# A change to a kernel

A Trainium2 kernel in Tile. Each change is traced through the code before it is run; then its result is given, and at the end why.

## The inputs

The reference program's inputs, by name, type and shape:

~~~text
L0_attn_x: float32 [16, 256, 128]
L0_attn_gamma: float32 [1, 1, 128]
L0_attn_beta: float32 [1, 1, 128]
L0_attn_w_qkv: float32 [128, 384]
L0_attn_w_out: float32 [128, 128]
L0_attn_b_out: float32 [128]
L0_ffn_gate_w: float32 [8, 128]
L0_ffn_w1: float32 [8, 128, 128]
L0_ffn_w2: float32 [8, 128, 128]
L0_ffn_w3: float32 [8, 128, 128]
L0_ffn_sw1: float32 [128, 128]
L0_ffn_sw2: float32 [128, 128]
L0_ffn_sw3: float32 [128, 128]
L0_ffn_expert_bias: float32 [8]
L1_attn_Wq: float32 [128, 1024]
L1_attn_Wk: float32 [128, 1024]
L1_attn_Wv: float32 [128, 1024]
L1_attn_Wo: float32 [1024, 128]
L1_attn_Kq: float32 [16, 64, 64]
L1_attn_Kk: float32 [16, 64, 64]
L1_ffn_Wqkv: float32 [6, 128, 3072]
L1_ffn_q_scale: float32 [6, 64]
L1_ffn_k_scale: float32 [6, 64]
L1_ffn_Wo: float32 [6, 1024, 128]
L1_ffn_ln_g: float32 [6, 128]
L1_ffn_ln_b: float32 [6, 128]
L1_ffn_W1: float32 [6, 128, 682]
L1_ffn_b1: float32 [6, 682]
L1_ffn_W2: float32 [6, 341, 128]
L1_ffn_b2: float32 [6, 128]
~~~

## The kernel

This version passes the check below. Parts that the changes do not touch are left out, as marked.

~~~python
import heapq
from contextlib import ExitStack
from functools import partial
from itertools import zip_longest
import concourse.bass as bass
import concourse.tile as tile
from concourse import mybir
from concourse._compat import with_exitstack
F32 = mybir.dt.float32
I32 = mybir.dt.int32
AF = mybir.ActivationFunctionType
ALU = mybir.AluOpType
AX = mybir.AxisListType
PSUM = bass.MemoryType.PSUM
P = 128
NSEQ = 16
SEQ = 256
TPS = SEQ // P
SPU = 2
NU = NSEQ // SPU
TPU = SPU * TPS
UT = SPU * SEQ
DEPTH = 6
HEADS = 16
DH = 64
WIN = 32
QB = 64
KB = QB + WIN
XW = WIN + SEQ + 1
NB = P // WIN
AHEAD = 3
NEXP = 8
INNER = HEADS * DH
DI = 341
FCH = [(0, 128), (128, 128), (256, 85)]
EPS = 1e-5
FEPS = 1e-12
class Buf:
    def __init__(self, kind):
        self.kind, self.left, self.t, self.slot = kind, 0, None, None
class Step:
    def __init__(self, eng, work, fn, after, takes, uses, rank, table, count):
        self.eng, self.work, self.fn, self.rank = eng, work, fn, rank
        self.count = count
        self.takes, self.uses, self.table = takes, uses, table
        self.next, self.wait = [], 0
        for b in (*takes, *uses):
            b.left += 1
        for s in after:
            s.next.append(self)
            self.wait += 1
class Plan:
    LAG = {"pe": 0.25, "act": 0.15, "dve": 0.12, "pool": 0.15, "sp": 2.0}
    SWITCH = 1.3
    BLOCK, SPAN = 256, 3.6
    def __init__(self, slots):
        self.slots, self.steps, self.tick = slots, [], 0
        self.free = {k: list(range(len(v))) for k, v in slots.items()}
    def step(self, eng, work, fn, after=(), takes=(), uses=(), rank=0, table=None, count=0):
        after = [a for a in after if a is not None]
        s = Step(eng, work, fn, after, takes, uses, rank, table, count)
        self.steps.append(s)
        return s
# ... lines 64 to 79 left out
    def _give(self, b):
        if b.kind != "bank":
            self.free[b.kind].append(b.slot)
            return
        p, h = b.slot
        half = self.free["half"]
        if (p, 1 - h) in half:
            half.remove((p, 1 - h))
            self.free["pair"].append(p)
        else:
            half.append(b.slot)
# ... lines 91 to 177 left out
    def _dense(self, s, now, past, events):
        room = self.BLOCK - s.count
        for t, c in reversed(past):
            room -= c
            if room < 0:
                wait = t + self.SPAN - s.work
                if wait > now + 1e-6:
                    self.unique -= 1
                    heapq.heappush(events, (wait, self.unique, None))
                    return True
                return False
        return False
    def _fits(self, kinds, k):
        want = kinds.count(k)
        if k == "bank":
            return want <= len(self.free["half"]) + 2 * len(self.free["pair"])
        return want <= len(self.free[k])
class Part:
    pass
def interleave(parts):
    for _ in zip_longest(*parts):
        pass
@with_exitstack
def tile_kernel(ctx: ExitStack, tc: tile.TileContext, a: dict, out: bass.AP):
    nc = tc.nc
    pe, act, dve, pool, sp = nc.tensor, nc.scalar, nc.vector, nc.gpsimd, nc.sync
    const = ctx.enter_context(tc.tile_pool(name="const", bufs=1))
    res = ctx.enter_context(tc.tile_pool(name="res", bufs=1))
    small = ctx.enter_context(tc.tile_pool(name="small", bufs=4))
    def load(pl, shape, src, name, **kw):
        t = pl.tile(shape, F32, name=name, tag=name, **kw)
        sp.dma_start(out=t, in_=src)
        return t
    def load_bc(pl, n, src, name, **kw):
        t = pl.tile([P, n], F32, name=name, tag=name, **kw)
        sp.dma_start(out=t, in_=src.partition_broadcast(P))
        return t
    ident = load(const, [P, P], a["c_ident"], "ident")
    nhalf = const.tile([P, 1], F32, name="nhalf")
    pool.memset(nhalf, -0.5)
    ones_mean = const.tile([P, P], F32, name="ones_mean")
    pool.memset(ones_mean, 1.0 / P)
    def bc(ap, shape, axis):
        return ap.unsqueeze(axis).to_broadcast(shape)
    def rsqrt(o, i, n):
        pool.tensor_tensor(o, i, nhalf.to_broadcast([P, n]), ALU.pow)
    def layernorm(dst, src, n):
        st = small.tile([P, n, 6], F32, name="ln_st", tag=f"ln_st{n}")
        mv = small.tile([P, n, 2], F32, name="ln_mv", tag=f"ln_mv{n}")
        ve = small.tile([P, n], F32, name="ln_ve", tag=f"ln_ve{n}")
        rs = small.tile([P, n], F32, name="ln_rs", tag=f"ln_rs{n}")
# ... lines 229 to 233 left out
        for j in range(n):
            dve.tensor_scalar(
                dst[:, j, :], src[:, j, :], mv[:, j, 0:1], rs[:, j : j + 1],
                ALU.subtract, ALU.mult,
            )
    def transpose4(ps, src, n):
        for j in range(n):
            pe.transpose(ps[:, j * P : (j + 1) * P], src[:, j, :], ident)
    def unit_dram(t, u):
        return t[u * SPU : (u + 1) * SPU].rearrange("s (t p) d -> p (s t) d", p=P)
    dr = ctx.enter_context(tc.tile_pool(name="dr", bufs=1, space=bass.MemoryType.DRAM))
    keep = [dr.tile([P, UT], F32, name=f"keep{u}", tag=f"keep{u}") for u in range(NU)]
    xs = [
        res.tile([P, SPU, XW], F32, name=f"xs{u}", tag=f"xs{u}") for u in range(NU)
    ]
    for u in range(NU):
        pool.memset(xs[u][:, :, 0 : WIN + 1], 0.0)
    wp = ctx.enter_context(tc.tile_pool(name="wp", bufs=1))
    def load_attn_weights(wp, i):
        w = {}
        w["qkv"] = wp.tile([P, 2 * INNER], F32, name="d_wqkv", tag="d_wqkv")
        sp.dma_start(out=w["qkv"], in_=a["L1_ffn_Wqkv"][i][:, : 2 * INNER])
        w["vo"] = wp.tile([P, HEADS, P], F32, name="d_wvo", tag="d_wvo")
        w["sc"] = load_bc(wp, 4 * DH, a["qk_scale"][i], "d_sc")
        return w
    def load_ffn_weights(wp, i):
        w = {}
        w["1"] = load(wp, [P, 2 * DI], a["L1_ffn_W1"][i], "d_w1")
        w["2"] = wp.tile([P, 3, P], F32, name="d_w2")
        sp.dma_start(
            out=w["2"][:, 0:2, :],
            in_=a["L1_ffn_W2"][i, 0:256].rearrange("(c p) d -> p c d", p=P),
        )
        sp.dma_start(out=w["2"][:85, 2, :], in_=a["L1_ffn_W2"][i, 256:DI])
        w["b"] = load(wp, [P, 9], a["d_bias"][i], "d_bias")
        return w
    abc = ctx.enter_context(ExitStack())
    xres = abc.enter_context(tc.tile_pool(name="xres", bufs=1))
    xu = [xres.tile([P, TPU, P], F32, name=f"xu{u}", tag=f"xu{u}") for u in range(NU)]
    with ExitStack() as st:
        wa = st.enter_context(tc.tile_pool(name="wa", bufs=1))
        sa = st.enter_context(tc.tile_pool(name="sa", bufs=2))
        pa = st.enter_context(tc.tile_pool(name="pa", bufs=8, space=PSUM))
        def ps():
            return pa.tile([P, 512], F32, name="pa_t", tag="pa")
        xin = []
        def load_x(u):
            t = sa.tile([P, TPU, P], F32, name="xin", bufs=3)
            sp.dma_start(out=t, in_=unit_dram(a["L0_attn_x"], u))
            xin.append(t)
# ... lines 284 to 291 left out
        for u in range(NU):
# ... lines 293 to 295 left out
            xn = sa.tile([P, TPU, P], F32, name="a_xn")
# ... lines 297 to 299 left out
            xnT = sa.tile([P, UT], F32, name="a_xnT")
            act.activation(xnT, pt, AF.Identity, bias=gb[:, 1:2], scale=gb[:, 0:1])
            pk = ps()
            pe.matmul(pk, lhsT=wqkv[:, P : 2 * P], rhs=xnT, start=True, stop=True)
            mk = small.tile([P, SPU], F32, name="a_mk")
# ... lines 305 to 307 left out
            ek = sa.tile([P, UT], F32, name="a_ek")
            sk = small.tile([P, SPU], F32, name="a_sk")
            for s in range(SPU):
                c = slice(s * SEQ, (s + 1) * SEQ)
                act.activation(
                    ek[:, c], pk[:, c], AF.Exp, bias=mk[:, s : s + 1],
                    accum_out=sk[:, s : s + 1],
                )
            rk = small.tile([P, SPU], F32, name="a_rk")
# ... lines 317 to 319 left out
            qT = sa.tile([P, UT], F32, name="a_qT")
# ... lines 321 to 327 left out
            v4 = sa.tile([P, TPU, P], F32, name="a_v4")
# ... lines 329 to 331 left out
            ek4 = sa.tile([P, TPU, P], F32, name="a_ek4")
            act.copy(ek4.rearrange("p j d -> p (j d)"), pe_k)
            pc = ps()
            cx = sa.tile([P, SPU, P], F32, name="a_cx")
# ... lines 336 to 342 left out
            for s in range(SPU):
                dve.scalar_tensor_tensor(
                    cx[:, s, :], pc[:, s * P : (s + 1) * P], rk[:, s : s + 1], bd,
                    ALU.mult, ALU.mult,
                )
            po = ps()
# ... lines 349 to 351 left out
            oT = sa.tile([P, UT], F32, name="a_oT")
# ... lines 353 to 359 left out
            y4 = sa.tile([P, TPU, P], F32, name="a_y4")
            dve.tensor_tensor(
                y4, py.rearrange("p (j d) -> p j d", d=P), bc(bo, [P, TPU, P], 1), ALU.add
            )
            dve.scalar_tensor_tensor(y4, x4, 2.0, y4, ALU.mult, ALU.add)
            layernorm(xu[u], y4, TPU)
    with ExitStack() as st:
        wb = st.enter_context(tc.tile_pool(name="wb", bufs=1))
        sb = st.enter_context(tc.tile_pool(name="sb", bufs=3))
        pb = st.enter_context(tc.tile_pool(name="pb", bufs=8, space=PSUM))
        NE1 = NEXP + 1
        def ps():
            return pb.tile([P, 512], F32, name="pb_t", tag="pb")
# ... lines 373 to 378 left out
        for u in range(NU):
# ... lines 380 to 382 left out
            xt = sb.tile([P, UT], F32, name="b_xT")
# ... lines 384 to 390 left out
            sc = sb.tile([P, TPU, NEXP], F32, name="b_sc")
# ... lines 392 to 394 left out
            bs = sb.tile([P, TPU, NEXP], F32, name="b_bs")
            dve.tensor_tensor(bs, sc, bc(eb, [P, TPU, NEXP], 1), ALU.add)
            sh = [P, TPU, NEXP, NEXP]
            gt = sb.tile(sh, F32, name="b_gt")
            eq = sb.tile(sh, F32, name="b_eq")
            dve.tensor_tensor(gt, bc(bs, sh, 2), bc(bs, sh, 3), ALU.is_gt)
            dve.tensor_tensor(eq, bc(bs, sh, 2), bc(bs, sh, 3), ALU.is_equal)
            eqf = eq.rearrange("p j a b -> p j (a b)")
            dve.tensor_tensor(eqf, eqf, bc(lt, [P, TPU, NEXP * NEXP], 1), ALU.mult)
            dve.tensor_tensor(gt, gt, eq, ALU.add)
            rank = sb.tile([P, TPU, NEXP], F32, name="b_rank")
            dve.tensor_reduce(rank, gt, AX.X, ALU.add)
            s1 = sb.tile([P, TPU, NE1], F32, name="b_s1")
            pool.memset(s1[:, :, NEXP:NE1], 1.0)
            dve.scalar_tensor_tensor(
                s1[:, :, 0:NEXP], rank, 1.5, sc, ALU.is_lt, ALU.mult
            )
            s2 = sb.tile([P, TPU, NE1], F32, name="b_s2")
            dve.tensor_tensor(s2, s1, s1, ALU.mult)
            r4 = sb.tile([P, TPU, P], F32, name="b_r4")
            for j in range(TPU):
                py = ps()
                xj = xt[:, j * P : (j + 1) * P]
                for g in range(3):
# ... lines 419 to 426 left out
                    h = sb.tile([P, 3, P], F32, name="b_h")
                    for k in range(3):
                        e = e0 + k
                        act.activation(
                            h[:, k, :], p1[:, k * P : (k + 1) * P], AF.Silu,
                            scale=s1[:, j, e : e + 1],
                        )
                    for k in range(3):
                        e = e0 + k
                        dve.scalar_tensor_tensor(
                            h[:, k, :], p3[:, k * P : (k + 1) * P], s2[:, j, e : e + 1],
                            h[:, k, :], ALU.mult, ALU.mult,
                        )
                    ph = ps()
                    transpose4(ph, h, 3)
                    hT = sb.tile([P, 3 * P], F32, name="b_hT")
# ... lines 443 to 451 left out
    with ExitStack() as st:
        wc = st.enter_context(tc.tile_pool(name="wc", bufs=1))
        wf = {}
        for nm in ("q", "k"):
            wf[nm] = wc.tile([P, INNER], F32, name=f"c_wf{nm}", tag=f"c_wf{nm}")
        with ExitStack() as pre:
            sp_ = pre.enter_context(tc.tile_pool(name="c_pre", bufs=1))
            pp_ = pre.enter_context(tc.tile_pool(name="c_pps", bufs=2, space=PSUM))
            for nm in ("q", "k"):
                wT = load(sp_, [P, 8, P], a[f"c_w{nm}T"], f"c_w{nm}T")
                kb = sp_.tile([P, 8, P], F32, name=f"c_kb{nm}", tag=f"c_kb{nm}")
                pool.memset(kb, 0.0)
                for h2 in range(2):
                    sl = slice(h2 * DH, (h2 + 1) * DH)
                    sp.dma_start(out=kb[sl, :, sl], in_=a[f"c_K{nm}"][h2])
                for hf in range(2):
                    pw = pp_.tile([P, 512], F32, name="c_pw")
                    for c in range(4):
# ... lines 470 to 472 left out
                        )
                    act.copy(wf[nm][:, hf * 512 : (hf + 1) * 512], pw)
        wv = load(wc, [P, INNER], a["L1_attn_Wv"], "c_wv")
        wo = load(
# ... lines 477 to 479 left out
        sc_ = st.enter_context(tc.tile_pool(name="sc", bufs=2))
        pf_ = st.enter_context(tc.tile_pool(name="pf", bufs=2, space=PSUM))
        pt_ = st.enter_context(tc.tile_pool(name="pt", bufs=2, space=PSUM))
        po_ = st.enter_context(tc.tile_pool(name="po", bufs=1, space=PSUM))
        def ps2():
            return pf_.tile([P, 1024], F32, name="pf_t", tag="pf")
        def ps1():
            return pt_.tile([P, 512], F32, name="pt_t", tag="pt")
        def features(q):
            q.va = sc_.tile([P, TPS, HEADS, DH + 1], F32, name="c_va")
            pool.memset(q.va[:, :, :, DH : DH + 1], 1.0)
            q.fT = {}
            fs = [P, HEADS, DH]
            for t in range(TPS):
                xj = q.xt[:, (q.s * TPS + t) * P : (q.s * TPS + t + 1) * P]
# ... lines 495 to 499 left out
                for nm in ("q", "k"):
                    pf = ps2()
                    for hf in range(2):
                        c = slice(hf * 512, (hf + 1) * 512)
                        pe.matmul(pf[:, c], lhsT=xj, rhs=wf[nm][:, c], start=True, stop=True)
                    f3 = pf.rearrange("p (h f) -> p h f", f=DH)
                    mx = sc_.tile([P, HEADS], F32, name="c_mx")
                    mn = sc_.tile([P, HEADS], F32, name="c_mn")
                    dve.tensor_reduce(mx, f3, AX.X, ALU.max)
                    dve.tensor_reduce(mn, f3, AX.X, ALU.min)
                    e = sc_.tile([P, HEADS, 2, DH], F32, name="c_e")
                    dve.tensor_tensor(e[:, :, 0, :], f3, bc(mx, fs, 2), ALU.subtract)
                    dve.tensor_tensor(e[:, :, 1, :], bc(mn, fs, 2), f3, ALU.subtract)
                    ef = e.rearrange("p h g f -> p (h g f)")
                    act.activation(ef, ef, AF.Exp)
                    sm = sc_.tile([P, 2 * HEADS], F32, name="c_sm")
                    e3 = e.rearrange("p h g f -> p (h g) f")
                    dve.tensor_reduce(sm, e3, AX.X, ALU.add)
                    dve.reciprocal(sm, sm)
                    pool.tensor_tensor(e3, e3, bc(sm, [P, 2 * HEADS, DH], 2), ALU.mult)
                    for g in range(4):
                        if t == 0:
                            q.fT[nm, g] = sc_.tile(
                                [P, 4, SEQ], F32, name=f"c_fT{nm}{g}", tag=f"c_fT{nm}", bufs=8
                            )
                        pz = ps1()
                        for k in range(4):
                            pe.transpose(
                                pz[:, k * P : (k + 1) * P],
                                e[:, 4 * g + k, :, :].rearrange("p g f -> p (g f)"), ident,
                            )
                        dve.tensor_scalar(
                            q.fT[nm, g][:, :, t * P : (t + 1) * P],
                            pz.rearrange("p (h n) -> p h n", n=P), FEPS, None, ALU.max,
                        )
                    yield
        def combine(q):
            y = sc_.tile([P, TPS, HEADS, DH], F32, name="c_y", bufs=1)
            for g in range(4):
                po = po_.tile([P, 2, 512], F32, name="c_po")
                for k in range(4):
                    h = 4 * g + k
                    qf, kf = q.fT["q", g][:, k, :], q.fT["k", g][:, k, :]
                    pA = ps1()
                    pe.matmul(pA[:, 0:SEQ], lhsT=kf[:, 0:P], rhs=qf, start=True, stop=True)
                    pe.matmul(
                        pA[:, SEQ : SEQ + P], lhsT=kf[:, P:SEQ], rhs=qf[:, P:SEQ],
                        start=True, stop=True,
                    )
                    A = sc_.tile([P, 3 * P], F32, name="c_A", bufs=3)
                    dve.tensor_tensor(A, pA[:, : 3 * P], tri, ALU.mult)
                    c = slice(k * (DH + 1), (k + 1) * (DH + 1))
                    pe.matmul(
                        po[:, 0, c], lhsT=A[:, 0:P], rhs=q.va[:, 0, h, :],
                        start=True, stop=True,
                    )
                    pe.matmul(
                        po[:, 1, c], lhsT=A[:, P : 2 * P], rhs=q.va[:, 0, h, :],
                        start=True, stop=False,
                    )
                    pe.matmul(
                        po[:, 1, c], lhsT=A[:, 2 * P : 3 * P], rhs=q.va[:, 1, h, :],
                        start=False, stop=True,
                    )
                o4 = po[:, :, : 4 * (DH + 1)].rearrange("p t (k d) -> p t k d", d=DH + 1)
                z = sc_.tile([P, TPS, 4], F32, name="c_z")
                dve.tensor_scalar(z, o4[:, :, :, DH], FEPS, None, ALU.add)
                dve.reciprocal(z, z)
                dve.tensor_tensor(
                    y[:, :, 4 * g : 4 * g + 4, :], o4[:, :, :, 0:DH],
                    bc(z, [P, TPS, 4, DH], 3), ALU.mult,
                )
                yield
            for t in range(TPS):
                j = q.s * TPS + t
                yT = sc_.tile([P, 8, P], F32, name="c_yT")
                yt = y[:, t, :, :].rearrange("p h d -> p (h d)")
                for hf in range(2):
                    pz = ps1()
                    for k in range(4):
                        c = 4 * hf + k
                        pe.transpose(
                            pz[:, k * P : (k + 1) * P], yt[:, c * P : (c + 1) * P], ident
                        )
                    act.copy(yT[:, 4 * hf : 4 * hf + 4, :].rearrange("p c n -> p (c n)"), pz)
                pr = ps1()
                for c in range(8):
                    pe.matmul(
                        pr[:, :P], lhsT=yT[:, c, :], rhs=wo[:, c, :],
                        start=(c == 0), stop=(c == 7),
                    )
                dve.tensor_tensor(q.r4[:, j, :], pr[:, :P], xu[q.u][:, j, :], ALU.add)
            if q.s == SPU - 1:
                layernorm(xu[q.u], q.r4, TPU)
                px = ps1()
                transpose4(px, xu[q.u], TPU)
                for h2 in range(2):
                    hp = slice(h2 * DH, (h2 + 1) * DH)
                    act.copy(
                        xs[q.u][hp, :, WIN + h2 : WIN + h2 + SEQ],
                        px[hp, :].rearrange("p (s n) -> p s n", s=SPU),
                    )
                sp.dma_start(out=keep[q.u], in_=xu[q.u].rearrange("p j d -> p (j d)"))
            yield
        before = None
        for u in range(NU):
            px = ps1()
            transpose4(px, xu[u], TPU)
            xt = sc_.tile([P, UT], F32, name="c_xT")
            act.copy(xt, px)
            r4 = sc_.tile([P, TPU, P], F32, name="c_r4")
            for s in range(SPU):
                q = Part()
                q.u, q.s, q.xt, q.r4 = u, s, xt, r4
                interleave([features(q)] if before is None else [combine(before), features(q)])
                before = q
        interleave([combine(before)])
    abc.close()
    with ExitStack() as st:
        wps = [wp, st.enter_context(tc.tile_pool(name="wp2", bufs=1))]
        wps = [wp, st.enter_context(tc.tile_pool(name="wp2", bufs=1))]
        cd = st.enter_context(tc.tile_pool(name="cd", bufs=1))
        sd = st.enter_context(tc.tile_pool(name="sd", bufs=3))
        pp = st.enter_context(tc.tile_pool(name="pp", bufs=1, space=PSUM))
        def several(pl, n, shape, name):
            return [pl.tile(shape, F32, name=f"{name}{k}", tag=f"{name}{k}") for k in range(n)]
        win = cd.tile([P, TPS, 2 * WIN], F32, name="d_win")
        for b in range(NB):
            r = slice(b * WIN, (b + 1) * WIN)
            o = (b % 2) * WIN
            sp.dma_start(out=win[r], in_=a["c_win"][r, :, o : o + 2 * WIN])
        rope = load(cd, [P, 2, TPS, 2 * DH], a["c_rope"], "d_rope")
        hs = [P, HEADS, DH]
        slots = {
            "pair": several(pp, 4, [P, 1024], "pp"),
            "kT": several(cd, 2, [P, 8, WIN + SEQ], "d_kT"),
            "qT": several(cd, 3, [P, 8, P], "d_qT"),
            "xw": several(cd, 2, [P, TPS * NB, P], "d_xw"),
            "sq": several(cd, 2, hs, "d_sq"),
            "t1": several(cd, 4, hs, "d_t1"),
            "t2": several(cd, 2, hs, "d_t2"),
            "e": several(cd, 2, [P, 8, 2, 2 * WIN], "d_e"),
            "eT": several(cd, 2, [P, 8, P], "d_eT"),
            "zT": several(cd, 2, [P, SEQ // QB, HEADS, QB], "d_zT"),
            "wj": several(cd, 1, [P, 3, 512], "d_wj"),
            "xc": several(cd, 1, [P, TPU, P], "f_xc"),
            "xn": several(cd, 1, [P, UT], "f_xn"),
            "h": several(cd, 4, [P, UT], "f_h"),
        }
        for kT in slots["kT"]:
            pool.memset(kT[:, :, 0:WIN], 0.0)
        plan = Plan(slots)
        step = plan.step
        def heads(ap):
            return ap.rearrange("p (h d) -> p h d", d=DH)
        def swapped(ap):
            return ap.rearrange("p (h x d) -> p h x d", x=2, d=DH // 2)[:, :, ::-1, :]
        def inv_norm(x, n):
            dve.tensor_scalar(x, x, 1e-24, None, ALU.max)
            y = sd.tile([P, n], F32, name="d_ny")
            t = sd.tile([P, n], F32, name="d_nt")
            dve.tensor_scalar(
                y.bitcast(I32), x.bitcast(I32), -0.5, 1597463007.0, ALU.mult, ALU.add
            )
            for _ in range(3):
                dve.tensor_tensor(t, y, y, ALU.mult)
                dve.scalar_tensor_tensor(t, t, -0.5, x, ALU.mult, ALU.mult)
                dve.scalar_tensor_tensor(y, t, 1.5, y, ALU.add, ALU.mult)
            return y
        def projections(q, t):
            rank = q.rank + t
            xj = q.x[:, WIN + t * P : WIN + (t + 1) * P]
            o = Part()
            t1s, adds, reds = [], [], []
            def product(qk, pj):
                for hf in range(2):
                    c = qk * INNER + hf * 512
                    pe.matmul(
                        pj.t[:, hf * 512 : (hf + 1) * 512], lhsT=xj,
                        rhs=q.w["qkv"][:, c : c + 512], start=True, stop=True,
                    )
            def first(qk, pj, t1):
                cc = slice(qk * DH, (qk + 1) * DH)
                dve.tensor_tensor(
                    t1.t, heads(pj.t), bc(q.lay.tab[:, 0, t, cc], hs, 1), ALU.mult
                )
            def second(qk, pj, t2):
                cc = slice(qk * DH, (qk + 1) * DH)
                h4 = [P, HEADS, 2, DH // 2]
                dve.tensor_tensor(
                    t2.t.rearrange("p h (x d) -> p h x d", x=2), swapped(pj.t),
                    bc(q.lay.tab[:, 1, t, cc].rearrange("p (x d) -> p x d", x=2), h4, 1),
                    ALU.mult,
                )
            def squares(qk, sq):
                if qk == 0:
                    o.ss = sd.tile([P, 2, HEADS], F32, name="d_ss")
                dve.tensor_reduce(o.ss[:, qk, :], sq.t, AX.X, ALU.add)
            def norms():
                o.rn = inv_norm(o.ss.rearrange("p g h -> p (g h)"), 2 * HEADS)
            def scale(qk, t1):
                pool.tensor_tensor(
                    t1.t, t1.t, bc(o.rn[:, qk * HEADS : (qk + 1) * HEADS], hs, 2), ALU.mult
                )
            def turn(t1, pz):
                for c in range(8):
                    pe.transpose(
                        pz.t[:, c * P : (c + 1) * P],
                        t1.t[:, 2 * c : 2 * c + 2, :].rearrange("p h d -> p (h d)"), ident,
                    )
            def put(dst, off, pz):
                act.copy(
                    dst.t[:, :, off : off + P], pz.t.rearrange("p (c n) -> p c n", n=P)
                )
            for qk in range(2):
                pj, sq, t1, t2 = Buf("pair"), Buf("sq"), Buf("t1"), Buf("t2")
                mm = step(
                    "pe", 1.76, partial(product, qk, pj), [*q.ready, *q.loaded, q.gate(t)],
                    [pj, t1], rank=rank, count=8,
                )
                s = step(
                    "act", 0.97,
                    lambda sq=sq, pj=pj: act.activation(sq.t, heads(pj.t), AF.Square),
                    [mm], [sq], [pj], rank,
                )
                a1 = step("dve", 1.14, partial(first, qk, pj, t1), [mm, q.tabbed], [], [pj, t1], rank)
                a2 = step("dve", 1.14, partial(second, qk, pj, t2), [mm, q.tabbed], [t2], [pj], rank)
                reds.append(step("dve", 1.14, partial(squares, qk, sq), [s, *reds], [], [sq], rank))
                adds.append(
                    step(
                        "pool", 2.35,
                        lambda t1=t1, t2=t2: pool.tensor_tensor(t1.t, t1.t, t2.t, ALU.add),
                        [a1, a2], [], [t1, t2], rank,
                    )
                )
                t1s.append(t1)
            nm = step("dve", 2.5, norms, reds, rank=rank)
            if t == 0:
                q.kT = Buf("kT")
            qT = Buf("qT")
            o.done = []
            for qk in range(2):
                dst, off = (q.kT, WIN + t * P) if qk else (qT, 0)
                pz = Buf("pair")
                m = step("pool", 1.9, partial(scale, qk, t1s[qk]), [nm, adds[qk]], [], [t1s[qk]], rank)
                tn = step("pe", 0.88, partial(turn, t1s[qk], pz), [m], [pz], [t1s[qk]], rank, count=16)
                new = [dst] if (qk == 0 or t == 0) else []
                o.done.append(
                    step(
                        "act", 0.97, partial(put, dst, off, pz), [tn], new,
                        [pz] + ([] if new else [dst]), rank,
                    )
                )
            q.turned.append(o.done[1])
            o.qT = qT
            q.tiles.append(o)
        def windows(q):
            pz, rank = Buf("pair"), q.rank
            def spread():
                x = q.x
                src = bass.AP(x.tensor, x.offset, [x.ap[0], [WIN, TPS * NB], [0, 2], [1, 2 * WIN]])
                act.copy(
                    xd.t.rearrange("p h d -> p (h d)").rearrange(
                        "p (b a k) -> p b a k", a=2, k=2 * WIN
                    ),
                    src,
                )
            def turn():
                for b in range(TPS * NB):
                    pe.transpose(
                        pz.t[:, b * P : (b + 1) * P],
                        xd.t.rearrange("p h d -> p (h d)")[:, b * P : (b + 1) * P], ident,
                    )
            xd, q.xw = Buf("sq"), Buf("xw")
            begun = every[q.n - 1].soft[0] if q.n else None
            dp = step("act", 0.97, spread, [*q.ready, begun], [xd, q.xw, pz], [], rank)
            tn = step("pe", 0.88, turn, [dp], [], [xd, pz], rank, count=16)
            q.spread = step(
                "act", 0.97,
                lambda: act.copy(q.xw.t.rearrange("p b d -> p (b d)"), pz.t), [tn], [], [pz, q.xw], rank,
            )
        def attention(q, t):
            rank = q.rank + t
            o = q.tiles[t]
            qT, kT = o.qT, q.kT
            pS, e, eT = Buf("pair"), Buf("e"), Buf("eT")
            def scores(g):
                for c in (2 * g, 2 * g + 1):
                    for par in range(2):
                        r = slice(par * DH, (par + 1) * DH)
                        s0 = par * 512 + c * 2 * WIN
                        for b in range(NB):
                            k0 = t * P + b * WIN
                            pe.matmul(
                                pS.t[b * WIN : (b + 1) * WIN, s0 : s0 + 2 * WIN],
                                lhsT=qT.t[r, c, b * WIN : (b + 1) * WIN],
                                rhs=kT.t[r, c, k0 : k0 + 2 * WIN],
                                start=True, stop=True,
                            )
            def mask():
                dve.tensor_tensor(
                    e.t.rearrange("p c a k -> p a c k"),
                    pS.t.rearrange("p (a c k) -> p a c k", a=2, k=2 * WIN),
                    win[:, t, :].unsqueeze(1).unsqueeze(1).to_broadcast([P, 2, 8, 2 * WIN]),
                    ALU.add,
                )
            def each():
                return e.t.rearrange("p c a k -> p (c a) k")
            es = [P, HEADS, 2 * WIN]
            def top():
                o.m = sd.tile([P, HEADS], F32, name="d_m")
                dve.tensor_reduce(o.m, each(), AX.X, ALU.max)
            def below():
                pool.tensor_tensor(each(), each(), bc(o.m, es, 2), ALU.subtract)
            def exps():
                ef = e.t.rearrange("p c a k -> p (c a k)")
                act.activation(ef, ef, AF.Exp)
            def total():
                o.z = sd.tile([P, HEADS], F32, name="d_z")
                dve.tensor_reduce(o.z, each(), AX.X, ALU.add)
                dve.reciprocal(o.z, o.z)
            def divide():
                pool.tensor_tensor(each(), each(), bc(o.z, es, 2), ALU.mult)
            def turn(pz):
                for c in range(8):
                    pe.transpose(
                        pz.t[:, c * P : (c + 1) * P],
                        e.t[:, c, :, :].rearrange("p a k -> p (a k)"), ident,
                    )
            def mix(g, pz):
                for j in range(2):
                    b = 2 * g + j
                    for par in range(2):
                        r = slice(par * DH, (par + 1) * DH)
                        pe.matmul(
                            pz.t[:, par * 512 : (par + 1) * 512].rearrange(
                                "p (c n) -> p c n", n=QB
                            )[:, :, j * WIN : (j + 1) * WIN],
                            lhsT=q.xw.t[r, t * NB + b, :],
                            rhs=eT.t[r, :, b * WIN : (b + 1) * WIN], start=True, stop=True,
                        )
            def put(g, pz):
                act.copy(q.zT.t[:, 2 * t + g, :, :].rearrange("p h n -> p (h n)"), pz.t)
            sc = []
            for g in range(4):
                sc.append(
                    step(
                        "pe", 0.48, partial(scores, g), [o.done[0], *q.turned[: t + 1], *sc[-1:]],
                        [] if g else [pS], [qT, kT] + ([pS] if g else []), rank, count=64,
                    )
                )
            mk = step("dve", 1.15, mask, sc, [e], [pS], rank)
            tp = step("dve", 1.15, top, [mk], [], [e], rank)
            be = step("pool", 1.95, below, [tp], [], [e], rank)
            ex = step("act", 1.0, exps, [be], [], [e], rank, ("exp", 0))
            q.soft.append(tp)
            sm = step("dve", 1.35, total, [ex], [], [e], rank)
            dv = step("pool", 1.95, divide, [sm], [], [e], rank)
            pz = Buf("pair")
            te = step("pe", 0.88, partial(turn, pz), [dv], [pz], [e], rank, count=16)
            pe_ = step(
                "act", 0.97,
                lambda: act.copy(eT.t.rearrange("p c n -> p (c n)"), pz.t), [te], [eT], [pz], rank,
            )
            if t == 0:
                q.zT = Buf("zT")
            for g in range(2):
                pz2 = Buf("pair")
                new = [q.zT] if t == 0 and g == 0 else []
                mx = step(
                    "pe", 0.95, partial(mix, g, pz2), [pe_, q.spread, *q.mixed[:1]], [pz2, *new],
                    [eT, q.xw] + ([] if new else [q.zT]), rank, count=16,
                )
                q.mixed.append(mx)
                q.outs.append(
                    step("act", 0.97, partial(put, g, pz2), [mx], [], [pz2, q.zT], rank)
                )
        def output(q):
            pr = Buf("bank")
            def product():
                for h in range(HEADS):
                    pe.matmul(
                        pr.t[:, :SEQ], lhsT=q.w["vo"][:, h, :], rhs=q.zT.t[:, :, h, :],
                        start=(h == 0), stop=(h == HEADS - 1),
                    )
            def add():
                for h2 in range(2):
                    hp = slice(h2 * DH, (h2 + 1) * DH)
                    xo = q.x[hp, WIN + h2 : WIN + h2 + SEQ]
                    dve.tensor_tensor(xo, pr.t[hp, :SEQ], xo, ALU.add)
            rank = q.rank + 1
            mm = step("pe", 6.9, product, [*q.outs, *q.lay.joined], [pr], [q.zT], rank, count=64)
            return step("dve", 0.9, add, [mm], [], [pr], rank)
        def join(i, lay, after, rank):
            wv = a["L1_ffn_Wqkv"][i][:, 2 * INNER :]
            wo = a["L1_ffn_Wo"][i].rearrange("(c p) d -> p c d", p=P)
            def fetch(g, b):
                sp.dma_start(out=b.t[:, 0, :], in_=wv[:, g * 512 : (g + 1) * 512])
                sp.dma_start(
                    out=b.t[:, 1, :].rearrange("p (c d) -> p c d", d=P),
                    in_=wo[:, 4 * g : 4 * g + 4, :],
                )
            def turn(b, pz):
                for c in range(4):
                    pe.transpose(
                        pz.t[:, c * P : (c + 1) * P], b.t[:, 0, c * P : (c + 1) * P], ident
                    )
            def product(b, pz):
                for c in range(4):
                    for par in range(2):
                        r = slice(par * DH, (par + 1) * DH)
                        h = 4 * par + c
                        pe.matmul(
                            pz.t[:, h * P : (h + 1) * P], lhsT=b.t[r, 2, c * P : (c + 1) * P],
                            rhs=b.t[r, 1, c * P : (c + 1) * P], start=True, stop=True,
                        )
            def put(g, pz):
                act.copy(
                    lay.w["vo"].rearrange("p (a c) d -> p a c d", a=2)[:, :, 4 * g : 4 * g + 4, :],
                    pz.t.rearrange("p (a c d) -> p a c d", a=2, d=P),
                )
            for g in range(2):
                b, pz, pt = Buf("wj"), Buf("pair"), Buf("bank")
                ld = step("sp", 2.0, partial(fetch, g, b), after, [b], [], rank)
                tn = step("pe", 0.45, partial(turn, b, pt), [ld], [pt], [b], rank, count=8)
                cp = step(
                    "act", 0.55, lambda b=b, pt=pt: act.copy(b.t[:, 2, :], pt.t), [tn], [], [b, pt], rank
                )
                pm = step("pe", 1.0, partial(product, b, pz), [cp], [pz], [b], rank, count=32)
                lay.joined.append(step("act", 0.97, partial(put, g, pz), [pm], [], [pz], rank))
        def feed_forward(u, w, after, loaded, rank):
            x = xs[u]
            px, pn, po = Buf("bank"), Buf("bank"), Buf("bank")
            xc, xn = Buf("xc"), Buf("xn")
            gates, firsts, hs_ = [], [], []
            o = Part()
            def turn():
                for s in range(SPU):
                    for t in range(TPS):
                        j = s * TPS + t
                        pe.transpose(
                            px.t[:, j * P : (j + 1) * P],
                            x[:, s, WIN + t * P : WIN + (t + 1) * P], ident,
                        )
            def stats():
                o.mv = sd.tile([P, TPU, 2], F32, name="f_mv")
                stt = sd.tile([P, TPU, 6], F32, name="f_st")
                o.ve = sd.tile([P, TPU], F32, name="f_ve")
                for j in range(TPU):
                    dve.bn_stats(stt[:, j, :], px.t[:, j * P : (j + 1) * P])
                for j in range(TPU):
                    dve.bn_aggr(o.mv[:, j, :], stt[:, j, :])
                dve.tensor_scalar(o.ve, o.mv[:, :, 1], EPS, None, ALU.add)
            def root():
                o.rs = sd.tile([P, TPU], F32, name="f_rs")
                rsqrt(o.rs, o.ve, TPU)
            def centre():
                for j in range(TPU):
                    dve.tensor_scalar(
                        xc.t[:, j, :], px.t[:, j * P : (j + 1) * P], o.mv[:, j, 0:1],
                        o.rs[:, j : j + 1], ALU.subtract, ALU.mult,
                    )
            def affine():
                act.activation(
                    xn.t, pn.t, AF.Identity, bias=w["b"][:, 7:8], scale=w["b"][:, 6:7]
                )
            def inner(g, c, pj):
                c0, n = FCH[c]
                pe.matmul(
                    pj.t[:n, :], lhsT=w["1"][:, g * DI + c0 : g * DI + c0 + n], rhs=xn.t,
                    start=True, stop=True,
                )
            def gelu(c, pj, h):
                n = FCH[c][1]
                act.activation(
                    h.t[:n, :], pj.t[:n, :], AF.Gelu, bias=w["b"][:n, 3 + c : 4 + c]
                )
            def gated(c, pj, h):
                n = FCH[c][1]
                dve.scalar_tensor_tensor(
                    h.t[:n, :], pj.t[:n, :], w["b"][:n, c : c + 1], h.t[:n, :],
                    ALU.add, ALU.mult,
                )
            def outer(hb):
                for c, (_, n) in enumerate(FCH):
                    pe.matmul(
                        po.t, lhsT=w["2"][:n, c, :], rhs=hb[c].t[:n, :],
                        start=(c == 0), stop=(c == 2),
                    )
            def add():
                for h2 in range(2):
                    hp = slice(h2 * DH, (h2 + 1) * DH)
                    xo = x[hp, :, WIN + h2 : WIN + h2 + SEQ]
                    dve.scalar_tensor_tensor(
                        xo, po.t[hp, :].rearrange("p (s n) -> p s n", s=SPU),
                        w["b"][hp, 8:9], xo, ALU.add, ALU.add,
                    )
            tn = step("pe", 0.45, turn, after, [px], [], rank)
            sx = step("dve", 1.7, stats, [tn], [], [px], rank)
            rt = step("pool", 1.1, root, [sx], rank=rank)
            cn = step("dve", 1.3, centre, [rt], [xc], [px], rank)
            tb = step("pe", 0.45, lambda: transpose4(pn.t, xc.t, TPU), [cn], [pn], [xc], rank)
            af = step("act", 0.7, affine, [tb, *loaded], [xn], [pn], rank)
            hb = [Buf("h") for _ in FCH]
            for c in range(len(FCH)):
                pg = Buf("bank")
                gm = step("pe", 0.86, partial(inner, 1, c, pg), [af], [pg], [xn], rank)
                gates.append(
                    step(
                        "act", 0.62, partial(gelu, c, pg, hb[c]), [gm], [hb[c]], [pg], rank,
                        ("gelu", len(FCH), rank),
                    )
                )
            for c in range(len(FCH)):
                pa = Buf("bank")
                am = step("pe", 0.86, partial(inner, 0, c, pa), [af, gates[c]], [pa], [xn], rank)
                firsts.append(
                    step("dve", 0.68, partial(gated, c, pa, hb[c]), [am, gates[c]], [], [pa, hb[c]], rank)
                )
            ou = step("pe", 2.58, partial(outer, hb), firsts, [po], hb, rank)
            return step("dve", 1.4, add, [ou], [], [po], rank)
        def make_tables(q, w):
            tab = cd.tile([P, 2, TPS, 2 * DH], F32, name="d_tab", bufs=2)
            for k in range(2):
                dve.tensor_tensor(
                    tab[:, k, :, :], rope[:, k, :, :],
                    bc(w["sc"][:, k * 2 * DH : (k + 1) * 2 * DH], [P, TPS, 2 * DH], 1),
                    ALU.mult,
                )
            q.tab = tab
        class Seq(Part):
            def gate(self, t):
                k = 2 * self.n + t - AHEAD
                return every[k // 2].soft[k % 2] if k >= 0 else None
        every, ffn, last = [], [[None] * NU for _ in range(DEPTH)], {}
        for i in range(DEPTH):
            lay = Part()
            def fetch_a(i=i, lay=lay):
                lay.w.update(load_attn_weights(wps[i % 2], i))
            def fetch_f(i=i, lay=lay):
                lay.wff.update(load_ffn_weights(wps[i % 2], i))
# ... lines 1041 to 1045 left out
            lf = step("sp", 4.0, fetch_f, [last.get(("f", i - 2))], rank=base)
            lb = step("dve", 0.8, partial(make_tables, lay, lay.w), [la], rank=base)
            join(i, lay, [la, begun], early)
            for u in range(NU):
                adds = []
                for s in range(SPU):
                    q = Seq()
# ... lines 1053 to 1064 left out
                    for t in range(TPS):
                        attention(q, t)
                    adds.append(output(q))
                ffn[i][u] = feed_forward(u, lay.wff, adds, [lf], q.rank + 3.5)
            last["a", i] = adds[-1]
            last["f", i] = ffn[i][NU - 1]
        with tc.manual_schedule():
            plan.run()
        def half(kind, u, h):
            b = slots[kind][u % 2]
            b = b.rearrange("p c a d -> p (c a d)") if len(b.shape) == 4 else b.rearrange("p h d -> p (h d)")
            return b[:, h * UT : (h + 1) * UT]
# ... lines 1077 to 1094 left out
def _constants(np):
# ... lines 1096 to 1105 left out
    first = band & ((np.arange(P)[:, None] >= QB) | (k >= WIN))
    win = np.where(np.stack([first, band], axis=1), 0.0, -3.0e38)
    c["c_win"] = np.tile(win[:, :, None, :], (1, 1, 4, 1)).reshape(P, TPS, 4 * KB)
    f = np.float32
# ... lines 1110 to 1115 left out
    power = ((t - SEQ // 2) / f(WIN // 2)).astype(np.float64)
    scale = base[None, :] ** power[:, None]
    scale = np.concatenate([scale, scale], -1)
    sign = np.where(np.arange(DH) < DH // 2, -1.0, 1.0)[None, :]
    qk = 8.0
    tab = np.stack(
        [
            np.stack([np.cos(freqs) * scale * qk, np.cos(freqs) / scale], axis=1),
            np.stack([np.sin(freqs) * sign * scale * qk, np.sin(freqs) * sign / scale], axis=1),
        ]
    )
# ... lines 1127 to 1129 left out
_PLAIN = [
# ... lines 1131 to 1154 left out
def kernel(**inputs):
# ... lines 1156 to 1160 left out
    args = {
        n: nc.dram_tensor(n, v.shape, mybir.dt.from_np(v.dtype), kind="ExternalInput").ap()
        for n, v in arrays.items()
    }
    out = nc.dram_tensor("out_0", (NSEQ, SEQ, P), F32, kind="ExternalOutput").ap()
# ... lines 1166 to 1170 left out
~~~

## The check

Each version is built for the chip and then run in the instruction-level simulator with its race detector on. The run must end, and the outputs must be finite and agree with the reference within bounds. A version can fail by a data race, a semaphore race, a deadlock, NaN or inf, wrong values, a read of memory that it has not written, or a refusal by the build. The simulator fills memory that was never written with NaN and refuses most reads of bytes that still belong to an earlier tile. Tile gives a tile its slot at its first write; tiles of one tag take their slots in the order in which the code first writes them, while other ready work may be reordered; a deadlock over slots is found when the kernel is built.

## Change 1, to the kernel above

~~~diff
--- before.py
+++ after.py
@@ -628,6 +628,7 @@
             r = slice(b * WIN, (b + 1) * WIN)
             o = (b % 2) * WIN
             sp.dma_start(out=win[r], in_=a["c_win"][r, :, o : o + 2 * WIN])
+        dve.tensor_scalar(win, win, 1e-13, None, ALU.mult)
         rope = load(cd, [P, 2, TPS, 2 * DH], a["c_rope"], "d_rope")
         hs = [P, HEADS, DH]
         slots = {
@@ -733,7 +734,7 @@
                     )
                 )
                 t1s.append(t1)
-            nm = step("dve", 2.5, norms, reds, rank=rank)
+            nm = o.normed = step("dve", 2.5, norms, reds, rank=rank)
             if t == 0:
                 q.kT = Buf("kT")
             qT = Buf("qT")
@@ -741,7 +742,9 @@
             for qk in range(2):
                 dst, off = (q.kT, WIN + t * P) if qk else (qT, 0)
                 pz = Buf("pair")
-                m = step("pool", 1.9, partial(scale, qk, t1s[qk]), [nm, adds[qk]], [], [t1s[qk]], rank)
+                m = adds[0]
+                if qk:
+                    m = step("pool", 1.9, partial(scale, qk, t1s[qk]), [nm, adds[qk]], [], [t1s[qk]], rank)
                 tn = step("pe", 0.88, partial(turn, t1s[qk], pz), [m], [pz], [t1s[qk]], rank, count=16)
                 new = [dst] if (qk == 0 or t == 0) else []
                 o.done.append(
@@ -810,10 +813,15 @@
                 o.m = sd.tile([P, HEADS], F32, name="d_m")
                 dve.tensor_reduce(o.m, each(), AX.X, ALU.max)
             def below():
-                pool.tensor_tensor(each(), each(), bc(o.m, es, 2), ALU.subtract)
+                dve.scalar_tensor_tensor(
+                    o.m, o.m, -1.0, o.rn[:, 0:HEADS], ALU.mult, ALU.mult
+                )
             def exps():
-                ef = e.t.rearrange("p c a k -> p (c a k)")
-                act.activation(ef, ef, AF.Exp)
+                for h in range(HEADS):
+                    act.activation(
+                        each()[:, h, :], each()[:, h, :], AF.Exp,
+                        bias=o.m[:, h : h + 1], scale=o.rn[:, h : h + 1],
+                    )
             def total():
                 o.z = sd.tile([P, HEADS], F32, name="d_z")
                 dve.tensor_reduce(o.z, each(), AX.X, ALU.add)
@@ -850,8 +858,8 @@
                 )
             mk = step("dve", 1.15, mask, sc, [e], [pS], rank)
             tp = step("dve", 1.15, top, [mk], [], [e], rank)
-            be = step("pool", 1.95, below, [tp], [], [e], rank)
-            ex = step("act", 1.0, exps, [be], [], [e], rank, ("exp", 0))
+            be = step("dve", 0.25, below, [tp, o.normed], rank=rank)
+            ex = step("act", 3.4, exps, [be], [], [e], rank, ("exp", 0))
             q.soft.append(tp)
             sm = step("dve", 1.35, total, [ex], [], [e], rank)
             dv = step("pool", 1.95, divide, [sm], [], [e], rank)
~~~

### Trace

**Step 1. The hunks in order.**
- After the `win` DMAs, `dve.tensor_scalar(win, win, 1e-13, None, ALU.mult)` rescales the mask in place, [P, 2, 64].
- `nm = o.normed = step(...)` keeps the norms step on the tile's Part.
- For `qk == 0` the pool `scale` step disappears, and `turn` waits on `adds[0]` instead.
- `below` becomes a Vector op writing `o.m` (tag `d_m`) and reading `o.rn` (the `d_ny` tile). `exps` becomes 16 activations over `e`, with pointer bias and scale.
- The `be` and `ex` steps get new engines, waits, costs and uses.

**Step 2. Mask rescale.** Who has written `win` before the read? `for b in range(NB)` has NB = 4, with rows 0-31, 32-63, 64-95 and 96-127, each `win[r]` over both t and all 64 columns. All bytes are loaded. The multiply is traced on the same tile before `plan.run()`, so Tile orders it after the four DMAs and before any `mask`. Values: 0 stays 0; -3.0e38 becomes -3e25. Both are normal fp32 numbers, and the immediate is also normal. Closed by `np.where(..., 0.0, -3.0e38)`.

**Step 3. Is the unscaled q still a valid transpose source?** For qk = 0, `t1` is taken by the product step, written by `first` (a1), then added to in place by the pool step `adds[0]`. `turn` now waits on `adds[0]` and uses `t1s[0]`. The `left` count is made by `step` itself, so the missing `scale` removes its own use: a1, add and turn remain, plus the take. For qk = 1, `m` is overwritten inside `if qk`, still waiting on `nm` and `adds[1]`. No bytes are unwritten, and no wait names a removed step.

**Step 4. Do rows and heads of `o.rn` match `e`?** `squares(qk, sq)` writes `o.ss[:, qk, :]`; flattened, columns 0:16 are q and 16:32 are k. Partition p is token p of tile t. In `scores`, query block b lands on `pS.t[b * WIN : (b + 1) * WIN, ...]`, so partition p is again token p.

`turn` puts heads 2c and 2c+1 in the two partition halves. `scores` uses half `par`, and `mask` maps it to `e[:, c, par, :]`. `each()` flattens to index 2c+par. For h = 0 this is c=0, par=0; for h = 7, c=3, par=1; for h = 15, c=7, par=1. Each matches `o.rn[:, h]`. k keeps its own normalisation, so the q factor alone is owed.

**Step 5. Are the values equal to the old softmax?** `below` gives `o.m = (max * -1) * rn`; `exps` gives exp(rn * e - rn * max). `y` approximates the positive inverse root, so the row maximum is unchanged in place and its exponent is about 0.

Can a masked entry overflow? `inv_norm` clamps with 1e-24, so rn is at most about 1e12, and rn * -3e25 is at least about -3e37, finite. That entry gives exp = 0 for any ordinary rn. With the old -3e38, a large rn would have overflowed; the first hunk removes that. Each query has its own key unmasked in the band, as far as the printed mask shows; the making of `band` in `_constants` is left out and unchanged.

**Step 6. Operands.** `scalar_tensor_tensor(o.m, o.m, -1.0, o.rn[:, 0:HEADS], ...)` has two SBUF inputs of [P, 16], starting at partition 0. Each activation reads and writes [P, 64] of SBUF in place, with [P, 1] bias and scale. The Trainium skill's ScalarE page gives out = func(scale * in + bias) with per-partition pointer operands. Legal. Vector-to-Vector and Vector-to-Scalar dependencies go through tiles, so Tile writes their waits.

**Step 7. `below` no longer lists `e`.** Could `e` be freed early? `ex`, `sm`, `dv` and `te` still use it, and `be` touches only `o.m` and `o.rn`. `be` waits on `tp` and `o.normed`, so both operands are emitted before it. Closed by `[tp, o.normed]`.

**Step 8. Does `d_m` with three slots now cycle?** Its last reader moves from `below` to `exps`. `e` has two slots, so mask(k+2) is emitted only after tile k's `te`, which follows exps(k). top(k+3) comes later still. Closed by `"e": several(cd, 2, ...)`.

**Step 9. Does `d_ny` with three slots cycle?** Its last reader moves from the pool `scale` to Scalar's exps(k). norms(k+3) needs one of the three slots back, likely tile k's, and the plan does not know this.

For k = 0: the products of tile 3 wait by `gate` on `every[0].soft[0]`, which is top(0). From there to norms(3) lie two products of 1.76, a Square of 0.97 and a reduction of 1.14 plus lags, over 5 µs planned. below(0) is ready right after top(0), costs 0.25 and has a lower rank. By those costs it precedes norms(3) on Vector, so norms(3) stalls only for exps(0).

A middle case, k = 20: products of 23 wait on `every[10].soft[0]`, top(20); the gap is the same. The last tiles have no successor.

**Step 10. Can exps(k) itself be behind something needing norms(k+3)?** In tile k+3's own chain, the first such step on Scalar is the k-side `put(k+3)`, reached only after norms (2.5), scale (1.9) and turn (0.88): roughly 11 µs after top(k). exps(k) can be planned about 0.6 µs after top(k), except while a gelu group `("gelu", len(FCH), rank)` holds the table. Three gelus cost 0.62 each plus a 1.3 switch, about 3.2 µs if issued together. The selection rule in `run` is left out, so a longer hold is not excluded. The q-side `put` no longer needs norms, so it adds no edge. This suspicion narrows to an unlikely order but does not close fully.

**Step 11. Other resources.** No pool grows. The 16 activations share one Exp function, so no table switch arises within them. `exps` costs 3.4 in the plan, which slows Scalar but orders nothing wrongly.

**Step 12. Weighing.** Values, layout, mask range and operands all close. The riskiest new access is the late read of `o.rn` in `exps`, held in three `d_ny` slots. `return every[k // 2].soft[k % 2] if k >= 0 else None` with AHEAD = 3 keeps norms(k+3) well behind top(k) and, by the printed costs, behind below(k). A deadlock over that slot remains the main alternative, needing a long table hold on Scalar. The forecast is a pass.

Verdict before the run: it passes the check (chance of passing: 70 in 100).

### Result

The version passed the check. It also gave the right result on a Trainium2 chip.

## Why change 1 passed

A near version produced NaN or inf:

~~~text
NonfiniteError: dt.float32@d_e0_9574_set+576:[[1024, 128], [1, 64]]_scaled_and_biased has 63 nonfinite elements, 0.76904296875%
~~~

From that version to this one:

~~~diff
--- before.py
+++ after.py
@@ -629,4 +629,5 @@
             o = (b % 2) * WIN
             sp.dma_start(out=win[r], in_=a["c_win"][r, :, o : o + 2 * WIN])
+        dve.tensor_scalar(win, win, 1e-13, None, ALU.mult)
         rope = load(cd, [P, 2, TPS, 2 * DH], a["c_rope"], "d_rope")
         hs = [P, HEADS, DH]
~~~

The fragile place is the fused activation in `exps`: `scale=o.rn[:, h : h + 1]` now multiplies masked scores too. The code loads -3.0e38 into masked places, while the largest finite fp32 is about 3.4e38. Any `rn` above about 1.13 therefore makes the product overflow, before Exp could turn it into zero.

The near version differs only by lacking `dve.tensor_scalar(win, win, 1e-13, None, ALU.mult)`. Its message names the `scaled_and_biased` value of a `d_e0` tile, with a [128, 64] access: 63 of 8192 elements, which is 0.769 percent. Offset 576 is 9 times 64, so this is likely head 9. The Trainium skill gives `func(scale * in + bias)`, so the scaled value arises before the function, as the message's name suggests.

With the line, the mask is about -3e25. The clamp `1e-24` in `inv_norm` holds `rn` to about 1e12, so the product stays near -3e37 at worst: finite, and still zero after Exp. Zero entries stay zero. The rule is fp32 range, applied to the code; the message confirms where it bites. The earlier form subtracted the row maximum and applied no scale to masked scores, so it needed no such line.

The trace in hindsight. The forecast was right. Step 5 decided it, with step 2: it bounds `rn` by the clamp and finds -3e37 finite, and says the old mask would overflow.

Step 1 is false for `ex`: only its cost changes, from 1.0 to 3.4, while its engine, wait and uses stay; `be` alone changes in all four. Step 8 is false in "mask(k+2) is emitted only after tile k's `te`": two `e` slots require only that one of tiles k and k+1 has released its slot. If k+1 finished first, k+2 could proceed while k still holds one. The printed lines do not show the order `run` picks.

Step 10 rested on the left-out selection in `run`; the pass settles the `d_ny` slot doubt for the schedule that was built, and the chip run gave right values. Other schedules are not run. The recounted sums hold: 5.63 before `norms`, 10.91 to the k-side put, 3.16 for three gelus.

To carry over. When a normalising factor moves into the scale of an activation after an additive mask, multiply the mask constant by the largest possible factor and check that the product stays inside fp32 range, and by the smallest expected factor and check that it still gives zero after Exp.
